# A change to a kernel

A Trainium2 kernel in raw Bass. Each change is traced through the code before it is run; then its result is given, and at the end why.

## The reference

~~~python
import numpy as np
import jax
import jax.numpy as jnp
def _softmax(x, axis=-1):
    return jax.nn.softmax(x, axis=axis)
def _gelu(x):
    return jax.nn.gelu(x, approximate=True)
def _silu(x):
    return jax.nn.silu(x)
def _sigmoid(x):
    return jax.nn.sigmoid(x)
def _layernorm(x, axis=-1, eps=1e-05):
    m = jnp.mean(x, axis=axis, keepdims=True)
    v = jnp.var(x, axis=axis, keepdims=True)
    return (x - m) / jnp.sqrt(v + eps)
def _scatter_add(tgt, idx, src, axis=0):
    return tgt.at[idx].add(src)
def _segment_sum(src, seg, n):
    return jax.ops.segment_sum(src, seg, n)
kernel_name = 'mk_seq_postln_d1_jaxref_r8_4d5402'
def setup_inputs(seed: int=0):
    np.random.seed(seed)
    _w = jnp.asarray
    def _L0_attn_setup():
        import jax, jax.numpy as jnp
        import numpy as np
        import math
        D_MODEL = 128
        D_STATE = 128
        D_CONV = 4
        EXPAND = 2
        HEADDIM = 64
        NGROUPS = 1
        D_INNER = EXPAND * D_MODEL
        NHEADS = D_INNER // HEADDIM
        CONV_DIM = D_INNER + 2 * NGROUPS * D_STATE
        D_IN_PROJ = 2 * D_INNER + 2 * NGROUPS * D_STATE + NHEADS
        EPS = 1e-05
        BATCH, SEQLEN = (2, 128)
        DT_MIN, DT_MAX, DT_FLOOR = (0.001, 0.1, 0.0001)
        key = jax.random.key(seed)
        ks = jax.random.split(key, 8)
        x = jax.random.normal(ks[0], (BATCH, SEQLEN, D_MODEL), jnp.float32)
        Win = jax.random.normal(ks[1], (D_IN_PROJ, D_MODEL), jnp.float32) / math.sqrt(D_MODEL)
        conv_w = jax.random.normal(ks[2], (CONV_DIM, D_CONV), jnp.float32) / math.sqrt(D_CONV)
        conv_b = jnp.zeros((CONV_DIM,), jnp.float32)
        dt = jnp.exp(jax.random.uniform(ks[3], (NHEADS,)) * (math.log(DT_MAX) - math.log(DT_MIN)) + math.log(DT_MIN))
        dt = jnp.clip(dt, DT_FLOOR)
        dt_bias = dt + jnp.log(-jnp.expm1(-dt))
        A_log = jnp.log(jax.random.uniform(ks[4], (NHEADS,), minval=1.0, maxval=16.0))
        D = jnp.ones((NHEADS,), jnp.float32)
        norm_w = jnp.ones((D_INNER,), jnp.float32)
        Wout = jax.random.normal(ks[5], (D_MODEL, D_INNER), jnp.float32) / math.sqrt(D_INNER)
        return dict(x=x, Win=Win, conv_w=conv_w, conv_b=conv_b, dt_bias=dt_bias, A_log=A_log, D=D, norm_w=norm_w, Wout=Wout)
    _L0_attn_in = _L0_attn_setup()
    def _L0_ffn_setup():
        import jax, jax.numpy as jnp
        import numpy as np
        E = 8
        TOP_K = 2
        D = 128
        DFF = 4 * D
        key = jax.random.key(seed)
        ks = jax.random.split(key, 6)
        b, s = (4, 128)
        x = jax.random.normal(ks[0], (b, s, D), dtype=jnp.float32)
        centroids = jax.random.normal(ks[1], (E, D), dtype=jnp.float32)
        W1 = jax.random.normal(ks[2], (E, D, DFF), dtype=jnp.float32) * (1.0 / np.sqrt(D))
        b1 = jax.random.normal(ks[3], (E, DFF), dtype=jnp.float32) * 0.01
        W2 = jax.random.normal(ks[4], (E, DFF, D), dtype=jnp.float32) * (1.0 / np.sqrt(DFF))
        b2 = jax.random.normal(ks[5], (E, D), dtype=jnp.float32) * 0.01
        return {'x': x, 'centroids': centroids, 'W1': W1, 'b1': b1, 'W2': W2, 'b2': b2}
    _L0_ffn_in = _L0_ffn_setup()
    _d = {'L0_attn_x': _L0_attn_in['x'], 'L0_attn_Win': _L0_attn_in['Win'], 'L0_attn_conv_w': _L0_attn_in['conv_w'], 'L0_attn_conv_b': _L0_attn_in['conv_b'], 'L0_attn_dt_bias': _L0_attn_in['dt_bias'], 'L0_attn_A_log': _L0_attn_in['A_log'], 'L0_attn_D': _L0_attn_in['D'], 'L0_attn_norm_w': _L0_attn_in['norm_w'], 'L0_attn_Wout': _L0_attn_in['Wout'], 'L0_ffn_centroids': _L0_ffn_in['centroids'], 'L0_ffn_W1': _L0_ffn_in['W1'], 'L0_ffn_b1': _L0_ffn_in['b1'], 'L0_ffn_W2': _L0_ffn_in['W2'], 'L0_ffn_b2': _L0_ffn_in['b2']}
    _x0 = _d['L0_attn_x']
    _d['L0_attn_x'] = jax.random.normal(jax.random.fold_in(jax.random.key(seed), 1), (16, 512, 128), dtype=_x0.dtype)
    del _x0
    return _d
def reference(L0_attn_x, L0_attn_Win, L0_attn_conv_w, L0_attn_conv_b, L0_attn_dt_bias, L0_attn_A_log, L0_attn_D, L0_attn_norm_w, L0_attn_Wout, L0_ffn_centroids, L0_ffn_W1, L0_ffn_b1, L0_ffn_W2, L0_ffn_b2):
    def _L0_attn_ref(x, Win, conv_w, conv_b, dt_bias, A_log, D, norm_w, Wout):
        import jax, jax.numpy as jnp
        import numpy as np
        import math
        D_MODEL = 128
        D_STATE = 128
        D_CONV = 4
        EXPAND = 2
        HEADDIM = 64
        NGROUPS = 1
        D_INNER = EXPAND * D_MODEL
        NHEADS = D_INNER // HEADDIM
        CONV_DIM = D_INNER + 2 * NGROUPS * D_STATE
        D_IN_PROJ = 2 * D_INNER + 2 * NGROUPS * D_STATE + NHEADS
        EPS = 1e-05
        BATCH, SEQLEN = (2, 128)
        DT_MIN, DT_MAX, DT_FLOOR = (0.001, 0.1, 0.0001)
        b, l, _ = x.shape
        zxbcdt = x @ Win.T
        z = zxbcdt[..., :D_INNER]
        xBC = zxbcdt[..., D_INNER:D_INNER + CONV_DIM]
        dt = zxbcdt[..., D_INNER + CONV_DIM:]
        xBC = jnp.transpose(xBC, (0, 2, 1))
        xBC = jax.lax.conv_general_dilated(xBC, conv_w[:, None, :], window_strides=(1,), padding=[(D_CONV - 1, 0)], feature_group_count=CONV_DIM, dimension_numbers=('NCH', 'OIH', 'NCH'))
        xBC = xBC + conv_b[None, :, None]
        xBC = jnp.transpose(xBC, (0, 2, 1))
        xBC = jax.nn.silu(xBC)
        x_ssm = xBC[..., :D_INNER].reshape(b, l, NHEADS, HEADDIM)
        Bm = xBC[..., D_INNER:D_INNER + D_STATE]
        Cm = xBC[..., D_INNER + D_STATE:]
        A = -jnp.exp(A_log)
        dtp = jax.nn.softplus(dt + dt_bias)
        dA = jnp.exp(dtp * A)
        def step(h, inp):
            dA_t, dt_t, x_t, B_t, C_t = inp
            dBx = (dt_t[:, :, None] * x_t)[..., None] * B_t[:, None, None, :]
            h = dA_t[:, :, None, None] * h + dBx
            y = jnp.einsum('bn,bhpn->bhp', C_t, h) + D[None, :, None] * x_t
            return (h, y)
        h0 = jnp.zeros((b, NHEADS, HEADDIM, D_STATE), x.dtype)
        xs = (jnp.moveaxis(dA, 1, 0), jnp.moveaxis(dtp, 1, 0), jnp.moveaxis(x_ssm, 1, 0), jnp.moveaxis(Bm, 1, 0), jnp.moveaxis(Cm, 1, 0))
        _, ys = jax.lax.scan(step, h0, xs)
        y = jnp.moveaxis(ys, 0, 1).reshape(b, l, D_INNER)
        yn = y * jax.lax.rsqrt(jnp.mean(y * y, axis=-1, keepdims=True) + EPS) * norm_w
        y = yn * jax.nn.silu(z)
        return y @ Wout.T
    def _L0_ffn_ref(x, centroids, W1, b1, W2, b2):
        import jax, jax.numpy as jnp
        import numpy as np
        E = 8
        TOP_K = 2
        D = 128
        DFF = 4 * D
        b, s, d = x.shape
        u = x.reshape(b * s, d)
        n = u.shape[0]
        gates = jax.nn.sigmoid(u @ centroids.T)
        if TOP_K < E:
            topk_vals, topk_idx = jax.lax.top_k(gates, TOP_K)
            mask = jnp.zeros_like(gates).at[jnp.arange(n)[:, None], topk_idx].set(topk_vals)
            gates = mask / jnp.sum(mask, axis=-1, keepdims=True)
        h = jax.nn.gelu(jnp.einsum('nd,edf->enf', u, W1) + b1[:, None, :], approximate=False)
        outs = jnp.einsum('enf,efd->end', h, W2) + b2[:, None, :]
        out = jnp.einsum('ne,end->nd', gates, outs)
        return out.reshape(b, s, d)
    x = L0_attn_x
    x = _layernorm(x + _L0_attn_ref(x, L0_attn_Win, L0_attn_conv_w, L0_attn_conv_b, L0_attn_dt_bias, L0_attn_A_log, L0_attn_D, L0_attn_norm_w, L0_attn_Wout), axis=-1)
    x = _layernorm(x + _L0_ffn_ref(x, L0_ffn_centroids, L0_ffn_W1, L0_ffn_b1, L0_ffn_W2, L0_ffn_b2), axis=-1)
    return x
_drawn_inputs = setup_inputs
def setup_inputs(seed=0):
    import zlib
    import numpy as np
    out = dict(_drawn_inputs(seed))
    spreads = {'L0_attn_conv_b': (0.0, 0.1), 'L0_attn_D': (1.0, 0.2), 'L0_attn_norm_w': (1.0, 0.2)}
    factors = {'L0_ffn_b1': 8.0, 'L0_ffn_b2': 8.0}
    for name, (base, spread) in spreads.items():
        noise = np.random.default_rng([zlib.crc32(name.encode()), seed]).standard_normal(out[name].shape)
        drawn = base * np.exp(spread * noise) if base else spread * noise
        out[name] = jnp.asarray(drawn.astype(out[name].dtype))
    for name, factor in factors.items():
        out[name] = (out[name] * factor).astype(out[name].dtype)
    return out
~~~

## The kernel

This version passes the check below. Parts that the changes do not touch are left out, as marked.

~~~python
from contextlib import ExitStack
import concourse.bass as bass
from concourse import mybir
from concourse.alu_op_type import AluOpType as ALU
F32 = mybir.dt.float32
BF16 = mybir.dt.bfloat16
I32 = mybir.dt.int32
U32 = mybir.dt.uint32
ACT = mybir.ActivationFunctionType
AX_X = mybir.AxisListType.X
P = 128
SEQS, TOKS = 16, 512
NC = TOKS // P
H, HD = 4, 64
DI = H * HD
CC = DI // P
XC = CC + 2
TAPS = 4
E, FF = 8, 512
FB = FF // P
EPS = 1e-5
PADN = 96
TOKENS = SEQS * TOKS
ROW = P + 2
REGION = TOKENS + P
TILES = 2 * TOKENS // P + E
SPARE = E * REGION
LOG_TERMS = (13, 11, 9, 7, 5, 3)
SP_STEPS = 13
LN_STEPS = 2
GATE_STEPS = 6
G0 = 2
POS_STEPS = 4
FIN_STEPS = 3
ON_POOL = 1
FIN = 4
# ... lines 37 to 40 left out
        self.par = off % 2
        self.use = half + off // 2
    def plus(self, d):
        return Seq(self.half, self.off + d)
def wait(eng, sem, value):
    if not isinstance(value, int) or value > 0:
        eng.wait_ge(sem, value)
def build(nc, t, out):
    ctx = ExitStack()
    with ctx:
        def sb(name, shape, dt=F32):
            return ctx.enter_context(nc.sbuf_tensor(name, shape, dt))
        def bank(name):
            return ctx.enter_context(nc.psum_tensor(name, [P, 512], F32))
        def sem(name):
            return ctx.enter_context(nc.semaphore(name))
        sorted_rows = nc.dram_tensor("sorted_rows", [SPARE + E * P, ROW], F32, kind="Internal").ap()
        moe_rows = nc.dram_tensor("moe_rows", [2 * TOKENS, P], F32, kind="Internal").ap()
# ... lines 59 to 73 left out
        ident = sb("ident", [P, P])
        upto = sb("upto", [P, P])
        after = sb("after", [P, P])
# ... lines 77 to 91 left out
        xD = [sb(f"xD{i}", [P, CC, TOKS]) for i in range(2)]
        vals = sb("vals", [P, SEQS, 5, NC * H])
        cur = [sb(f"cur{i}", [P, 5, NC * H]) for i in range(2)]
        lhsA = [sb(f"lhsA{i}", [P, H, P]) for i in range(2)]
        L = [sb(f"L{i}", [P, H, P]) for i in range(2)]
        Gm = sb("Gm", [P, NC, P])
        M = [sb(f"M{i}", [P, H, P]) for i in range(2)]
# ... lines 99 to 135 left out
        RING = 8
        xs = [sb(f"xs{i}", [P, ROW]) for i in range(RING)]
        sT = Btok
        w1e = [M[i][:, :, :].rearrange("p h s -> p (h s)") for i in range(2)]
        hT = L
        b2e = [lhsA[i // 2][:, i % 2, :] for i in range(4)]
        ye = [yv[i // 2][:, i % 2, :] for i in range(4)]
        land = ([Gm[:, :, :], uT[:, :].rearrange("p (c d) -> p c d", c=NC)]
                + [big[:, k, :].rearrange("p (c d) -> p c d", c=NC)
# ... lines 145 to 160 left out
        pl = [bank(f"pl{i}") for i in range(2)]
        p4 = bank("p4")
        p5 = bank("p5")
        p6 = bank("p6")
# ... lines 165 to 169 left out
        const_ready = sem("const_ready")
# ... lines 171 to 173 left out
        xres_in = [sem(f"xres_in{i}") for i in range(2)]
        names_pe = ("xT_psum", "dt_psum", "proj_psum", "z_psum", "sums_psum", "diff_psum", "G_psum",
                    "tr_psum", "off_psum", "y_psum", "state_psum", "ss_psum", "out_psum", "uT_psum",
                    "logit_psum", "rank_psum")
        (xT_psum, dt_psum, proj_psum, z_psum, sums_psum, diff_psum, G_psum, tr_psum, off_psum, y_psum,
         state_psum, ss_psum, out_psum, uT_psum, logit_psum, rank_psum) = [sem(n) for n in names_pe]
        names_act = ("xT_ready", "abs_done", "ev_ready", "L_ready", "tap0_done", "Btok_ready", "sq_done", "cur_ready",
                     "uT_ready", "rowB_ready", "eg_ready", "decays_ready", "xc_ready", "sz_ready",
                     "xD_ready")
        (xT_ready, abs_done, ev_ready, L_ready, tap0_done, Btok_ready, sq_done, cur_ready, uT_ready, rowB_ready,
         eg_ready, decays_ready, xc_ready, sz_ready, xD_ready) = [sem(n) for n in names_act]
        names_dve = ("x1_ready", "Gm_ready", "M_ready", "Xdt_ready", "v_ready", "yv_ready", "state_ready",
                     "sp_step", "a_ready", "tap_done", "conv_done", "carried_ready", "ln_step", "ve_ready", "shift_ready",
                     "u_ready", "gate_step", "chosen_ready", "ms_ready", "pos_step", "rank_read",
                     "slot_ready")
        (x1_ready, Gm_ready, M_ready, Xdt_ready, v_ready, yv_ready, state_ready, sp_step, a_ready,
         tap_done, conv_done, carried_ready, ln_step, ve_ready, shift_ready, u_ready, gate_step, chosen_ready,
         ms_ready, pos_step, rank_read, slot_ready) = [sem(n) for n in names_dve]
        names_pool = ("lhsA_ready", "Xdd_ready", "decayed_ready", "g_ready", "rms_ready", "rstd_ready")
        (lhsA_ready, Xdd_ready, decayed_ready, g_ready, rms_ready, rstd_ready) = [sem(n) for n in names_pool]
        scattered = [[sem(f"scattered_{'AB'[k]}{i}") for k in range(2)] for i in range(2)]
        table_step = sem("table_step")
        table_ready = sem("table_ready")
# ... lines 197 to 208 left out
            sem(n) for n in ("moe_sum", "fin_step", "fve_ready", "frs_ready", "fnb_ready", "fout_ready")]
        W_LOADS = 11
        MOE_W_LOADS = 3
        CONSTS = 4
        def wait_apart(eng, sem, value):
            if not isinstance(value, int):
                value = eng.to_reg(value)
            eng.wait_ge(const_ready, CONSTS)
            eng.wait_ge(sem, value)
        block = ctx.enter_context(nc.Block())
# ... lines 219 to 221 left out
        def tokens(ap, n=H):
            return ap.rearrange("p (c h) -> p c h", h=n)
        def per_head(ap, c):
            return ap[:, c * H:(c + 1) * H].unsqueeze(2).broadcast_to([P, H, HD])
        def heads(ap):
            return ap.rearrange("p (h d) -> p h d", h=H)
        def is_last(s, k):
            return isinstance(s.n, int) and s.n > SEQS - 1 - k
        def slots(eng, slot_fn):
            for k in range(-1, SEQS + 1):
                slot_fn(Seq(0, k), 0 <= k < SEQS, k < SEQS - 1, k > 0)
# ... lines 233 to 294 left out
        def _(pe):
            def project_block(q, k):
                if k == 0:
                    wait(pe, sz_ready, CC * (q.n - 1) + 1)
                else:
                    wait(pe, conv_done, XC * q.n + k - 1)
                pe.matmul(pj[k % 2][:, :], w_xbc[:, k * P:(k + 1) * P], xT[:, q.n, :],
                          start=True, stop=True).then_inc(proj_psum, 1)
            def z_block(q, k):
                if k > 0:
                    wait(pe, carried_ready, (NC - 1) * q.n)
                else:
                    pe.wait_ge(conv_done, XC * q.n + 3)
                pe.matmul((pj[0], p6)[k][:, :], w_z[:, k * P:(k + 1) * P], xT[:, q.n, :],
                          start=True, stop=True).then_inc(z_psum, 1)
            def exponents(n, c):
                pe.wait_ge(lhsA_ready, n + 1)
                wait(pe, M_ready, n - 1)
                for h in range(H):
                    mm = pe.matmul(pl[c % 2][:, h * P:(h + 1) * P], lhsA[c % 2][:, h, :], upto[:, :],
                                   start=True, stop=True)
                mm.then_inc(diff_psum, 1)
            def enter_x(q):
                pe.wait_ge(x_in[q], 16)
                wait(pe, xT_ready, q - 1)
                for c in range(NC):
                    mm = pe.transpose((p5, p7)[q % 2][:, c * P:(c + 1) * P], land[q][:, c, :], ident[:, :])
                mm.then_inc(xT_psum, 1)
            def enter_dt(q):
                pe.wait_ge(xT_ready, q + 1)
                o, first = (p6, 0) if q < G0 else (pl[1], G0)
                for c in range(NC):
                    at = ((q - first) * NC + c) * H
                    mm = pe.matmul(o[:, at:at + PADN], xT[:, q, c * P:(c + 1) * P], w_dt[:, :],
                                   start=True, stop=True, skip_group_check=True)
                mm.then_inc(dt_psum, 1)
            def sums(lo, hi, masks, done):
                for k, mask in enumerate(masks):
                    w = (hi - lo) * NC * H
                    mm = pe.matmul(p4[:, k * w:(k + 1) * w], mask[:, :], vals[:, lo:hi, 1, :],
                                   start=True, stop=True, skip_group_check=True)
                mm.then_inc(sums_psum, 1)
            def enter_all():
# ... lines 338 to 347 left out
                for k in range(2, SEQS):
# ... lines 349 to 351 left out
                    if k == 4:
                        pe.wait_ge(a_ready, 1)
                        sums(0, G0, (upto, after, ones), 1)
                        project_block(q, 2)
                    elif k == 6:
                        exponents(0, 0)
                        project_block(q, 3)
                    elif k == 10:
                        z_block(q, 0)
                enter_dt(SEQS - 1)
                pe.wait_ge(v_ready, 1)
                z_block(q, 1)
                inner_products(q)
            def inner_products(q):
                pe.wait_ge(xc_ready, XC * (q.n + 1))
                wait(pe, ms_ready, q.n)
                for c in range(NC):
                    tok = slice(c * P, (c + 1) * P)
                    mm = pe.matmul(p7[:, tok], xc[q.par][:, CC, tok], xc[q.par][:, CC + 1, tok],
                                   start=True, stop=True)
                mm.then_inc(G_psum, 1)
            def slot_pe(s, scan, project, route):
# ... lines 374 to 377 left out
                for c in range(NC):
                    tok = slice(c * P, (c + 1) * P)
                    n = NC * s.n + c
                    if scan and (c + 1 < NC or project):
                        if not route and c == 0:
                            pe.wait_ge(v_ready, 2)
                        exponents(n + 1, c + 1)
                    if scan:
                        pe.wait_ge(Xdt_ready, n) if not isinstance(n, int) or n > 0 else None
                        wait(pe, Btok_ready, (NC - 1) * s.n + c)
                        if c == 0:
                            wait(pe, x1_ready, NC * s.n)
# ... lines 390 to 394 left out
                        if c > 0:
                            pe.wait_ge(state_ready, (NC - 1) * s.n + c)
                            pe.matmul(p6[:, 0:DI], xc[s.par][:, CC + 1, tok], state[(c - 1) % 2][:, :],
                                      start=True, stop=True).then_inc(off_psum, 1)
                    if project:
                        project_block(q, c)
                    if scan:
                        pe.wait_ge(M_ready, n + 1)
                        pe.wait_ge(Xdt_ready, n + 1)
                        if c > 0:
# ... lines 405 to 416 left out
                        if c + 1 < NC:
# ... lines 418 to 421 left out
                            pe.matmul(p6[:, DI:2 * DI], Btok[c % 2][:, :], Xdd[c % 2][:, :],
                                      start=True, stop=True).then_inc(state_psum, 1)
                    if route and c == 1:
                        pe.wait_ge(u_ready, NC * (r.n + 1))
                        wait(pe, rank_read, r.n)
                        if isinstance(r.n, int) and r.n == 0:
                            pe.wait_ge(decays_ready, 3)
                        for k in range(NC):
                            mm = pe.transpose(p4[:, k * P:(k + 1) * P], rowA[r.par][:, k, 0:P], ident[:, :])
                        mm.then_inc(uT_psum, 1)
                    if not route and c == 1:
                        pe.wait_ge(a_ready, 2)
                        pe.wait_ge(decays_ready, 1)
                        sums(G0, SEQS, (upto, after), 2)
                    if not route and c == 2:
                        pe.wait_ge(decays_ready, 2)
                        sums(G0, SEQS, (ones,), 3)
                    if route and c == 2:
                        pe.wait_ge(uT_ready, r.n + 1)
                        for k in range(NC):
                            mm = pe.matmul(p4[:, k * PADN:(k + 1) * PADN], uT[:, k * P:(k + 1) * P],
                                           w_gate[:, :], start=True, stop=True)
                        mm.then_inc(logit_psum, 1)
                if project:
                    z_block(q, 0)
# ... lines 447 to 523 left out
        def _(act):
# ... lines 525 to 532 left out
            def exp_exponents(n, c):
                act.wait_ge(diff_psum, n + 1)
                act.activation(pl[c % 2][:, :], pl[c % 2][:, :], ACT.Exp).then_inc(L_ready, 1)
            def enter_x(q):
                act.wait_ge(xT_psum, q + 1)
                act.copy(xT[:, q, :], (p5, p7)[q % 2][:, :]).then_inc(xT_ready, 1)
            def enter_dt(g, lo, hi):
                w = (hi - lo) * NC * H
                act.wait_ge(v_ready, g + 1)
                act.activation(ev[:, 0:w], v[:, 0:w], ACT.Abs).then_inc(abs_done, 1)
                act.wait_ge(abs_done, g + 1)
                act.activation(ev[:, 0:w], ev[:, 0:w], ACT.Exp, scale=-1.0).then_inc(ev_ready, 1)
            def decay(done, lo, hi, first, last):
                act.wait_ge(sums_psum, done)
                act.activation(vals[:, lo:hi, first:last, :],
                               p4[:, 0:(last - first) * (hi - lo) * NC * H].rearrange(
                                   "p (k n e) -> p n k e", k=last - first, e=NC * H),
                               ACT.Exp).then_inc(decays_ready, 1)
            def set_current(q):
                wait(act, Xdt_ready, NC * (q.n - 1))
                wait(act, Xdd_ready, (NC - 1) * (q.n - 1))
                wait(act, lhsA_ready, NC * (q.n - 1))
                wait(act, decayed_ready, (NC - 2) * (q.n - 1))
                wait(act, carried_ready, (NC - 1) * (q.n - 1))
                if isinstance(q.n, int) and q.n <= G0:
                    act.wait_ge(a_ready, 1 if q.n < G0 else 2)
                    act.wait_ge(decays_ready, 1 if q.n < G0 else 3)
                act.copy(cur[q.par][:, :, :], vals[:, q.n, :, :]).then_inc(cur_ready, 1)
            def tap0(q, c):
                act.wait_ge(proj_psum, XC * q.n + c + 1)
                wait(act, xc_ready, XC * (q.n - 1) + c + 1)
                act.activation(acc[:, c, :], pj[c % 2][:, :], ACT.Identity, bias=conv_b[:, c:c + 1],
                               scale=conv_w[:, c, TAPS - 1:TAPS]).then_inc(tap0_done, 1)
            def activate(q, k):
                act.wait_ge(conv_done, XC * q.n + k + 1)
                wait(act, y_psum, NC * (q.n - 1))
                act.activation(xc[q.par][:, k, :], acc[:, k, :], ACT.Silu).then_inc(xc_ready, 1)
# ... lines 570 to 578 left out
            def enter_all():
# ... lines 580 to 590 left out
                enter_x(5)
                tap0(q, 2)
                enter_x(6)
                exp_exponents(0, 0)
                tap0(q, 3)
                for k in range(7, 13):
                    enter_x(k)
                activate(q, 0)
                activate(q, 1)
# ... lines 600 to 614 left out
            def slot_act(s, scan, project, route):
# ... lines 616 to 619 left out
                for c in range(NC):
# ... lines 621 to 637 left out
                        tap0(q, c)
                    if project and c == 1:
                        set_current(q)
                    if not route and c == 2:
                        decay(2, G0, SEQS, 2, 4)
                    if not route and c == 3:
                        decay(3, G0, SEQS, 4, 5)
# ... lines 645 to 701 left out
        def _(dve):
            def chain(s, base):
                count = [base]
                def link(ins, apart=False):
                    count[0] = count[0] + 1
                    ins.then_inc(s, 1)
                    if apart:
                        wait_apart(dve, s, count[0])
                    else:
                        dve.wait_ge(s, count[0])
                return link
            link = chain(const_step, 1)
            dve.memset(w_dt[:, :], 0.0).then_inc(padding_zero, 1)
            dve.memset(w_gate[:, :], 0.0).then_inc(padding_zero, 1)
            dve.memset(ones[:, :], 1.0).then_inc(const_ready, 1)
            dve.memset(ones_b[:, :], 1.0).then_inc(const_ready, 1)
            dve.memset(neg_half[:, :], -0.5).then_inc(const_ready, 1)
            dve.wait_ge(w_in, 16 * W_LOADS)
            dve.wait_ge(const_step, 1)
# ... lines 721 to 724 left out
            def tap(q, k, j):
                done = (TAPS - 2) * (XC * q.n + k)
                if j == 1:
                    dve.wait_ge(tap0_done, XC * q.n + k + 1)
                else:
                    dve.wait_ge(tap_done, done + j - 1)
                ins = dve.scalar_tensor_tensor(
                    out=acc[:, k, j:TOKS], in0=pj[k % 2][:, 0:TOKS - j],
                    scalar=conv_w[:, k, TAPS - 1 - j:TAPS - j], in1=acc[:, k, j:TOKS],
                    op0=ALU.mult, op1=ALU.add)
                if j < TAPS - 1:
                    ins.then_inc(tap_done, 1)
                else:
                    ins.then_inc(conv_done, 1)
            def enter_dt(g, lo, hi):
                o = (p6, pl[1])[g]
                seqs, w = hi - lo, (hi - lo) * NC * H
                dve.wait_ge(dt_psum, hi)
                dve.tensor_tensor(tokens(v[:, 0:w]), tokens(o[:, 0:w]),
                                  dt_bias[:, :].unsqueeze(1).broadcast_to([P, seqs * NC, H]),
                                  ALU.add).then_inc(v_ready, 1)
            def softplus(g, lo, hi):
# ... lines 747 to 764 left out
                for k in range(lo, hi):
                    ins = dve.tensor_tensor(tokens(vals[:, k, 1, :]), tokens(vals[:, k, 0, :]),
                                            neg_a[:, :].unsqueeze(1).broadcast_to([P, NC, H]), ALU.mult)
                ins.then_inc(a_ready, 1)
            def mask_chunk(s, c):
                n = NC * s.n + c
                dve.wait_ge(Gm_ready, s.n + 1)
                dve.wait_ge(L_ready, n + 1)
                wait(dve, y_psum, n - 1)
                dve.tensor_tensor(M[c % 2][:, :, :], pl[c % 2][:, :].rearrange("p (h t) -> p h t", h=H),
                                  Gm[:, c, :].unsqueeze(1).broadcast_to([P, H, P]),
                                  ALU.mult).then_inc(M_ready, 1)
            def take_ranks(r):
                dve.wait_ge(rank_psum, r.n + 1)
                dve.tensor_tensor(rows[:, :, :], p4[:, 0:NC * E].rearrange("p (c e) -> p c e", e=E),
                                  next_row[:, :].unsqueeze(1).broadcast_to([P, NC, E]), ALU.add)
                dve.tensor_tensor(gsum[:, :], top[:, :, 0], top[:, :, 1], ALU.add).then_inc(pos_step, 1)
                dve.wait_ge(pos_step, POS_STEPS * r.n + 1)
                dve.tensor_tensor(next_row[:, :], p4[:, NC * E:(NC + 1) * E], next_row[:, :],
                                  ALU.add).then_inc(rank_read, 1)
# ... lines 785 to 811 left out
            def statistics(s):
# ... lines 813 to 821 left out
                dve.wait_ge(ln_step, LN_STEPS * s.n + 2)
                dve.tensor_scalar(ve[:, :], mv[:, :, 1], EPS, None, ALU.add).then_inc(ve_ready, 1)
            def slot_dve(s, scan, project, route):
                q, r = s.plus(1), s.plus(-1)
                if project and not scan:
                    enter_dt(0, 0, G0)
                    softplus(0, 0, G0)
                    for k in range(XC):
                        for j in range(1, TAPS):
                            tap(q, k, j)
                    enter_dt(1, G0, SEQS)
# ... lines 833 to 842 left out
                for c in range(NC):
# ... lines 844 to 860 left out
                    if route and c == 1:
                        dve.wait_ge(rstd_ready, r.n + 1)
                        dve.scalar_tensor_tensor(out=shift[:, :], in0=mv[:, :, 0], scalar=-1.0,
                                                 in1=rstd[:, :], op0=ALU.mult,
                                                 op1=ALU.mult).then_inc(shift_ready, 1)
                    if scan and c + 1 < NC:
                        mask_chunk(s, c + 1)
                    if project and c > 0:
                        tap(q, c - 1, 2)
                    if project and c > 0:
                        tap(q, c - 1, 3)
# ... lines 872 to 1034 left out
        def _(pool):
            NCONST = [0]
            def step(ins):
                NCONST[0] += 1
                ins.then_inc(pool_const, 1)
                pool.wait_ge(pool_const, NCONST[0])
            step(pool.memset(ident[:, :], 0.0))
            step(pool.affine_select(out=ident[:, :], in_=ident[:, :], compare_op=ALU.not_equal, fill=1.0,
                                    base=0, pattern=[[-1, P]], channel_multiplier=1))
            step(pool.memset(upto[:, :], 0.0))
            step(pool.affine_select(out=upto[:, :], in_=upto[:, :], compare_op=ALU.is_gt, fill=1.0,
                                    base=0, pattern=[[-1, P]], channel_multiplier=1))
            step(pool.memset(after[:, :], 0.0))
# ... lines 1048 to 1062 left out
            step(pool.memset(pad_tile[:, :], 0.0))
            pool.iota(pad_tile[:, P:P + 1].bitcast(I32), pattern=[[0, 1]], base=2 * TOKENS,
                      channel_multiplier=1).then_inc(const_ready, 1)
            def expand(n, c, dA):
                wait(pool, diff_psum, n - 1)
                pool.tensor_tensor(lhsA[c % 2][:, :, :], after[:, :].unsqueeze(1).broadcast_to([P, H, P]),
                                   dA[:, (c % NC) * H:(c % NC + 1) * H].unsqueeze(2).broadcast_to([P, H, P]),
                                   ALU.mult).then_inc(lhsA_ready, 1)
            def gate_y(s, c):
                n = NC * s.n + c
                pool.wait_ge(yv_ready, n + 1)
                pool.wait_ge(sz_ready, CC * (s.n + 1))
                wait(pool, out_psum, s.n)
                pool.tensor_tensor(gt[:, :, c * P:(c + 1) * P], yv[c % 2][:, :, :],
                                   sz[s.par][:, :, c * P:(c + 1) * P], ALU.mult).then_inc(g_ready, 1)
            def scatter(q, c, k):
                if (c, k) == (0, 0):
                    wait_apart(pool, slot_ready, q.n + 1)
                pool.indirect_dma_start(
                    out=sorted_rows[:, :],
                    out_offset=bass.IndirectOffsetOnAxis(slot[q.par][:, c, k:k + 1], 0),
                    in_=(rowA, rowB)[k][q.par][:, c, :], in_offset=None).then_inc(scattered[q.par][k], 16)
            def decay_state(s, c):
                pool.wait_ge(state_ready, (NC - 1) * s.n + c)
                pool.tensor_tensor(heads(decayed[:, :]), heads(state[(c - 1) % 2][:, :]),
                                   per_head(cur[s.par][:, 4, :], c), ALU.mult).then_inc(decayed_ready, 1)
            def decay_x(s, c):
                pool.wait_ge(Xdt_ready, NC * s.n + c + 1)
                wait(pool, state_psum, (NC - 1) * s.n + c - 1)
                pool.tensor_tensor(heads(Xdd[c % 2][:, :]), heads(Xdt[c % 2][:, :]),
                                   per_head(cur[s.par][:, 3, :], c), ALU.mult).then_inc(Xdd_ready, 1)
            def slot_pool(s, scan, project, route):
                q, r = s.plus(1), s.plus(-1)
                old = s.plus(-2)
                scatters = not (isinstance(s.n, int) and s.n < 2)
                n = NC * s.n
                if project and not scan:
                    pool.wait_ge(a_ready, 1)
                    for c in range(3):
                        expand(c, c, vals[:, 0, 1, :])
                    return
                if scan:
                    pool.wait_ge(cur_ready, s.n + 1)
                    decay_x(s, 0)
                if route:
                    pool.wait_ge(ve_ready, r.n + 1)
                    pool.tensor_tensor(rstd[:, :], ve[:, :], neg_half[:, :], ALU.pow).then_inc(rstd_ready, 1)
                if scan:
                    decay_state(s, 1)
                    decay_x(s, 1)
                    expand(n + 3, 3, cur[s.par][:, 1, :])
                    gate_y(s, 0)
                if scatters:
                    scatter(old, 0, 0)
                if scan:
                    decay_state(s, 2)
                    decay_x(s, 2)
                if project:
                    pool.wait_ge(cur_ready, q.n + 1)
                    expand(n + 4, 4, cur[q.par][:, 1, :])
                if scan:
                    gate_y(s, 1)
                if scatters:
                    scatter(old, 1, 0)
                    scatter(old, 2, 0)
                if project:
                    expand(n + 5, 5, cur[q.par][:, 1, :])
                if scan:
                    gate_y(s, 2)
                if scatters:
                    scatter(old, 3, 0)
                    scatter(old, 0, 1)
                if scan:
                    gate_y(s, NC - 1)
                    pool.wait_ge(ms_ready, s.n + 1)
                    if not (isinstance(s.n, int) and s.n < 1):
                        pool.wait_ge(x1_ready, NC * s.n)
                    pool.tensor_tensor(rms[:, :], ms[:, :], neg_half[:, :], ALU.pow).then_inc(rms_ready, 1)
                if project:
                    expand(n + 6, 6, cur[q.par][:, 1, :])
                if scatters:
                    for c in range(1, NC):
                        scatter(old, c, 1)
            slots(pool, slot_pool)
            for k in range(2):
# ... lines 1148 to 1179 left out
def kernel(L0_attn_x, L0_attn_Win, L0_attn_conv_w, L0_attn_conv_b, L0_attn_dt_bias, L0_attn_A_log,
# ... lines 1181 to 1185 left out
    def arr(x):
        return np.ascontiguousarray(x)
# ... lines 1188 to 1207 left out
    t = {n: nc.dram_tensor(f"in_{n}", a.shape, mybir.dt.from_np(a.dtype), kind="ExternalInput").ap()
         for n, a in arrays.items()}
    out = nc.dram_tensor("out_0", [SEQS, TOKS, P], F32, kind="ExternalOutput").ap()
# ... lines 1211 to 1214 left out
~~~

## The check

Each version is built for the chip and then run in the instruction-level simulator with its race detector on. The run must end, and the outputs must be finite and agree with the reference within bounds. A version can fail by a data race, a semaphore race, a deadlock, NaN or inf, wrong values, a read of memory that it has not written, or a refusal by the build. The simulator fills memory that was never written with NaN and refuses most reads of bytes that still belong to an earlier tile.

## Change 1, to the kernel above

~~~diff
--- before.py
+++ after.py
@@ -30,6 +30,9 @@
 LN_STEPS = 2
 GATE_STEPS = 6
 G0 = 2
+Q = 32
+KS = 3 * Q
+NH = NC * H
 POS_STEPS = 4
 FIN_STEPS = 3
 ON_POOL = 1
@@ -92,7 +95,14 @@
         xD = [sb(f"xD{i}", [P, CC, TOKS]) for i in range(2)]
         vals = sb("vals", [P, SEQS, 5, NC * H])
         cur = [sb(f"cur{i}", [P, 5, NC * H]) for i in range(2)]
-        lhsA = [sb(f"lhsA{i}", [P, H, P]) for i in range(2)]
+        parts = sb("parts", [P, SEQS, KS], BF16)
+        rest = sb("rest", [P, SEQS, NH])
+        S = [sb(f"S{i}", [KS, P], BF16) for i in range(2)]
+        pick_t = sb("pick_t", [KS, NH, P], BF16)
+        pick_s = sb("pick_s", [KS, NC, H * P], BF16)
+        which = sb("which", [KS, NH])
+        ident_b = sb("ident_b", [P, P], BF16)
+        b2e_mem = sb("b2e_mem", [P, 4, P])
         L = [sb(f"L{i}", [P, H, P]) for i in range(2)]
         Gm = sb("Gm", [P, NC, P])
         M = [sb(f"M{i}", [P, H, P]) for i in range(2)]
@@ -138,7 +148,7 @@
         sT = Btok
         w1e = [M[i][:, :, :].rearrange("p h s -> p (h s)") for i in range(2)]
         hT = L
-        b2e = [lhsA[i // 2][:, i % 2, :] for i in range(4)]
+        b2e = [b2e_mem[:, i, :] for i in range(4)]
         ye = [yv[i // 2][:, i % 2, :] for i in range(4)]
         land = ([Gm[:, :, :], uT[:, :].rearrange("p (c d) -> p c d", c=NC)]
                 + [big[:, k, :].rearrange("p (c d) -> p c d", c=NC)
@@ -174,23 +184,23 @@
         xres_in = [sem(f"xres_in{i}") for i in range(2)]
         names_pe = ("xT_psum", "dt_psum", "proj_psum", "z_psum", "sums_psum", "diff_psum", "G_psum",
                     "tr_psum", "off_psum", "y_psum", "state_psum", "ss_psum", "out_psum", "uT_psum",
-                    "logit_psum", "rank_psum")
+                    "logit_psum", "rank_psum", "S_psum")
         (xT_psum, dt_psum, proj_psum, z_psum, sums_psum, diff_psum, G_psum, tr_psum, off_psum, y_psum,
-         state_psum, ss_psum, out_psum, uT_psum, logit_psum, rank_psum) = [sem(n) for n in names_pe]
-        names_act = ("xT_ready", "abs_done", "ev_ready", "L_ready", "tap0_done", "Btok_ready", "sq_done", "cur_ready",
+         state_psum, ss_psum, out_psum, uT_psum, logit_psum, rank_psum, S_psum) = [sem(n) for n in names_pe]
+        names_act = ("xT_ready", "abs_done", "ev_ready", "L_ready", "tap0_done", "Btok_ready", "sq_done", "cur_ready", "S_ready",
                      "uT_ready", "rowB_ready", "eg_ready", "decays_ready", "xc_ready", "sz_ready",
                      "xD_ready")
-        (xT_ready, abs_done, ev_ready, L_ready, tap0_done, Btok_ready, sq_done, cur_ready, uT_ready, rowB_ready,
+        (xT_ready, abs_done, ev_ready, L_ready, tap0_done, Btok_ready, sq_done, cur_ready, S_ready, uT_ready, rowB_ready,
          eg_ready, decays_ready, xc_ready, sz_ready, xD_ready) = [sem(n) for n in names_act]
         names_dve = ("x1_ready", "Gm_ready", "M_ready", "Xdt_ready", "v_ready", "yv_ready", "state_ready",
                      "sp_step", "a_ready", "tap_done", "conv_done", "carried_ready", "ln_step", "ve_ready", "shift_ready",
                      "u_ready", "gate_step", "chosen_ready", "ms_ready", "pos_step", "rank_read",
-                     "slot_ready")
+                     "slot_ready", "parts_ready", "split_step")
         (x1_ready, Gm_ready, M_ready, Xdt_ready, v_ready, yv_ready, state_ready, sp_step, a_ready,
          tap_done, conv_done, carried_ready, ln_step, ve_ready, shift_ready, u_ready, gate_step, chosen_ready,
-         ms_ready, pos_step, rank_read, slot_ready) = [sem(n) for n in names_dve]
-        names_pool = ("lhsA_ready", "Xdd_ready", "decayed_ready", "g_ready", "rms_ready", "rstd_ready")
-        (lhsA_ready, Xdd_ready, decayed_ready, g_ready, rms_ready, rstd_ready) = [sem(n) for n in names_pool]
+         ms_ready, pos_step, rank_read, slot_ready, parts_ready, split_step) = [sem(n) for n in names_dve]
+        names_pool = ("picks_made", "Xdd_ready", "decayed_ready", "g_ready", "rms_ready", "rstd_ready")
+        (picks_made, Xdd_ready, decayed_ready, g_ready, rms_ready, rstd_ready) = [sem(n) for n in names_pool]
         scattered = [[sem(f"scattered_{'AB'[k]}{i}") for k in range(2)] for i in range(2)]
         table_step = sem("table_step")
         table_ready = sem("table_ready")
@@ -209,7 +219,7 @@
             sem(n) for n in ("moe_sum", "fin_step", "fve_ready", "frs_ready", "fnb_ready", "fout_ready")]
         W_LOADS = 11
         MOE_W_LOADS = 3
-        CONSTS = 4
+        CONSTS = 5
         def wait_apart(eng, sem, value):
             if not isinstance(value, int):
                 value = eng.to_reg(value)
@@ -307,12 +317,18 @@
                     pe.wait_ge(conv_done, XC * q.n + 3)
                 pe.matmul((pj[0], p6)[k][:, :], w_z[:, k * P:(k + 1) * P], xT[:, q.n, :],
                           start=True, stop=True).then_inc(z_psum, 1)
-            def exponents(n, c):
-                pe.wait_ge(lhsA_ready, n + 1)
+            def turn_parts(q, o):
+                pe.matmul(o, parts[:, q.n, :], ident_b[:, :], start=True, stop=True).then_inc(S_psum, 1)
+            def exponents(q, c):
+                n = NC * q.n + c
+                if c == 0:
+                    pe.wait_ge(S_ready, q.n + 1)
                 wait(pe, M_ready, n - 1)
+                pe.matmul(pl[c % 2][:, :], S[q.par][:, :], pick_s[:, c, :], start=True, stop=False,
+                          skip_group_check=True)
                 for h in range(H):
-                    mm = pe.matmul(pl[c % 2][:, h * P:(h + 1) * P], lhsA[c % 2][:, h, :], upto[:, :],
-                                   start=True, stop=True)
+                    mm = pe.matmul(pl[c % 2][:, h * P:(h + 1) * P], pick_t[:, c * H + h, :], S[q.par][:, :],
+                                   start=False, stop=True, skip_group_check=True)
                 mm.then_inc(diff_psum, 1)
             def enter_x(q):
                 pe.wait_ge(x_in[q], 16)
@@ -354,12 +370,17 @@
                         sums(0, G0, (upto, after, ones), 1)
                         project_block(q, 2)
                     elif k == 6:
-                        exponents(0, 0)
+                        pe.wait_ge(parts_ready, 1)
+                        pe.wait_ge(v_ready, 1)
+                        turn_parts(q, p6[0:KS, P:2 * P])
                         project_block(q, 3)
+                    elif k == 8:
+                        pe.wait_ge(picks_made, 1)
+                        exponents(q, 0)
                     elif k == 10:
                         z_block(q, 0)
                 enter_dt(SEQS - 1)
-                pe.wait_ge(v_ready, 1)
+                pe.wait_ge(S_ready, 1)
                 z_block(q, 1)
                 inner_products(q)
             def inner_products(q):
@@ -381,7 +402,7 @@
                     if scan and (c + 1 < NC or project):
                         if not route and c == 0:
                             pe.wait_ge(v_ready, 2)
-                        exponents(n + 1, c + 1)
+                        exponents(s if c + 1 < NC else q, (c + 1) % NC)
                     if scan:
                         pe.wait_ge(Xdt_ready, n) if not isinstance(n, int) or n > 0 else None
                         wait(pe, Btok_ready, (NC - 1) * s.n + c)
@@ -398,6 +419,13 @@
                                       start=True, stop=True).then_inc(off_psum, 1)
                     if project:
                         project_block(q, c)
+                    if project and c == 1:
+                        if q.n == G0:
+                            pe.wait_ge(parts_ready, 2)
+                            pe.wait_ge(decays_ready, 3)
+                        if route:
+                            wait(pe, rank_read, r.n)
+                        turn_parts(q, p4[0:KS, 0:P])
                     if scan:
                         pe.wait_ge(M_ready, n + 1)
                         pe.wait_ge(Xdt_ready, n + 1)
@@ -424,6 +452,8 @@
                     if route and c == 1:
                         pe.wait_ge(u_ready, NC * (r.n + 1))
                         wait(pe, rank_read, r.n)
+                        if project:
+                            pe.wait_ge(S_ready, q.n + 1)
                         if isinstance(r.n, int) and r.n == 0:
                             pe.wait_ge(decays_ready, 3)
                         for k in range(NC):
@@ -432,9 +462,12 @@
                     if not route and c == 1:
                         pe.wait_ge(a_ready, 2)
                         pe.wait_ge(decays_ready, 1)
+                        pe.wait_ge(parts_ready, 1)
+                        pe.wait_ge(S_ready, 2)
                         sums(G0, SEQS, (upto, after), 2)
                     if not route and c == 2:
                         pe.wait_ge(decays_ready, 2)
+                        pe.wait_ge(parts_ready, 2)
                         sums(G0, SEQS, (ones,), 3)
                     if route and c == 2:
                         pe.wait_ge(uT_ready, r.n + 1)
@@ -551,13 +584,16 @@
             def set_current(q):
                 wait(act, Xdt_ready, NC * (q.n - 1))
                 wait(act, Xdd_ready, (NC - 1) * (q.n - 1))
-                wait(act, lhsA_ready, NC * (q.n - 1))
                 wait(act, decayed_ready, (NC - 2) * (q.n - 1))
                 wait(act, carried_ready, (NC - 1) * (q.n - 1))
                 if isinstance(q.n, int) and q.n <= G0:
                     act.wait_ge(a_ready, 1 if q.n < G0 else 2)
                     act.wait_ge(decays_ready, 1 if q.n < G0 else 3)
                 act.copy(cur[q.par][:, :, :], vals[:, q.n, :, :]).then_inc(cur_ready, 1)
+            def keep_parts(q, o):
+                act.wait_ge(S_psum, q.n + 1)
+                wait(act, diff_psum, NC * (q.n - 1))
+                act.copy(S[q.par][:, :], o).then_inc(S_ready, 1)
             def tap0(q, c):
                 act.wait_ge(proj_psum, XC * q.n + c + 1)
                 wait(act, xc_ready, XC * (q.n - 1) + c + 1)
@@ -591,9 +627,12 @@
                 enter_x(5)
                 tap0(q, 2)
                 enter_x(6)
+                keep_parts(q, p6[0:KS, P:2 * P])
+                tap0(q, 3)
+                enter_x(7)
+                enter_x(8)
                 exp_exponents(0, 0)
-                tap0(q, 3)
-                for k in range(7, 13):
+                for k in range(9, 13):
                     enter_x(k)
                 activate(q, 0)
                 activate(q, 1)
@@ -638,6 +677,7 @@
                         tap0(q, c)
                     if project and c == 1:
                         set_current(q)
+                        keep_parts(q, p4[0:KS, 0:P])
                     if not route and c == 2:
                         decay(2, G0, SEQS, 2, 4)
                     if not route and c == 3:
@@ -713,6 +753,7 @@
             link = chain(const_step, 1)
             dve.memset(w_dt[:, :], 0.0).then_inc(padding_zero, 1)
             dve.memset(w_gate[:, :], 0.0).then_inc(padding_zero, 1)
+            dve.memset(parts[:, :, :], 0.0).then_inc(const_ready, 1)
             dve.memset(ones[:, :], 1.0).then_inc(const_ready, 1)
             dve.memset(ones_b[:, :], 1.0).then_inc(const_ready, 1)
             dve.memset(neg_half[:, :], -0.5).then_inc(const_ready, 1)
@@ -766,14 +807,25 @@
                     ins = dve.tensor_tensor(tokens(vals[:, k, 1, :]), tokens(vals[:, k, 0, :]),
                                             neg_a[:, :].unsqueeze(1).broadcast_to([P, NC, H]), ALU.mult)
                 ins.then_inc(a_ready, 1)
+            def split(g, lo, hi):
+                sums = p4[:, 0:(hi - lo) * NH].rearrange("p (n e) -> p n e", e=NH)
+                high, mid, low = (parts[:, lo:hi, Q * k:Q * k + NH] for k in range(3))
+                link = chain(split_step, 3 * g)
+                dve.wait_ge(sums_psum, g + 1)
+                dve.wait_ge(decays_ready, g + 1)
+                link(dve.tensor_copy(high, sums))
+                link(dve.tensor_tensor(rest[:, lo:hi, :], sums, high, ALU.subtract))
+                link(dve.tensor_copy(mid, rest[:, lo:hi, :]))
+                dve.tensor_tensor(low, rest[:, lo:hi, :], mid, ALU.subtract).then_inc(parts_ready, 1)
             def mask_chunk(s, c):
                 n = NC * s.n + c
                 dve.wait_ge(Gm_ready, s.n + 1)
                 dve.wait_ge(L_ready, n + 1)
                 wait(dve, y_psum, n - 1)
-                dve.tensor_tensor(M[c % 2][:, :, :], pl[c % 2][:, :].rearrange("p (h t) -> p h t", h=H),
-                                  Gm[:, c, :].unsqueeze(1).broadcast_to([P, H, P]),
-                                  ALU.mult).then_inc(M_ready, 1)
+                dve.scalar_tensor_tensor(
+                    out=M[c % 2][:, :, :], in0=pl[c % 2][:, :].rearrange("p (h t) -> p h t", h=H), scalar=1.0,
+                    in1=Gm[:, c, :].unsqueeze(1).broadcast_to([P, H, P]), op0=ALU.min,
+                    op1=ALU.mult).then_inc(M_ready, 1)
             def take_ranks(r):
                 dve.wait_ge(rank_psum, r.n + 1)
                 dve.tensor_tensor(rows[:, :, :], p4[:, 0:NC * E].rearrange("p (c e) -> p c e", e=E),
@@ -826,7 +878,10 @@
                 if project and not scan:
                     enter_dt(0, 0, G0)
                     softplus(0, 0, G0)
-                    for k in range(XC):
+                    for j in range(1, TAPS):
+                        tap(q, 0, j)
+                    split(0, 0, G0)
+                    for k in range(1, XC):
                         for j in range(1, TAPS):
                             tap(q, k, j)
                     enter_dt(1, G0, SEQS)
@@ -865,6 +920,8 @@
                                                  op1=ALU.mult).then_inc(shift_ready, 1)
                     if scan and c + 1 < NC:
                         mask_chunk(s, c + 1)
+                    if not route and c == 2:
+                        split(1, G0, SEQS)
                     if project and c > 0:
                         tap(q, c - 1, 2)
                     if project and c > 0:
@@ -1041,6 +1098,7 @@
             step(pool.memset(ident[:, :], 0.0))
             step(pool.affine_select(out=ident[:, :], in_=ident[:, :], compare_op=ALU.not_equal, fill=1.0,
                                     base=0, pattern=[[-1, P]], channel_multiplier=1))
+            step(pool.tensor_copy(ident_b[:, :], ident[:, :]))
             step(pool.memset(upto[:, :], 0.0))
             step(pool.affine_select(out=upto[:, :], in_=upto[:, :], compare_op=ALU.is_gt, fill=1.0,
                                     base=0, pattern=[[-1, P]], channel_multiplier=1))
@@ -1063,11 +1121,13 @@
             step(pool.memset(pad_tile[:, :], 0.0))
             pool.iota(pad_tile[:, P:P + 1].bitcast(I32), pattern=[[0, 1]], base=2 * TOKENS,
                       channel_multiplier=1).then_inc(const_ready, 1)
-            def expand(n, c, dA):
-                wait(pool, diff_psum, n - 1)
-                pool.tensor_tensor(lhsA[c % 2][:, :, :], after[:, :].unsqueeze(1).broadcast_to([P, H, P]),
-                                   dA[:, (c % NC) * H:(c % NC + 1) * H].unsqueeze(2).broadcast_to([P, H, P]),
-                                   ALU.mult).then_inc(lhsA_ready, 1)
+            def make_picks():
+                step(pool.tensor_tensor(which[:, :], ident[0:KS, 0:NH], ident[0:KS, Q:Q + NH], ALU.add))
+                step(pool.tensor_tensor(which[:, :], which[:, :], ident[0:KS, 2 * Q:2 * Q + NH], ALU.add))
+                step(pool.tensor_copy(pick_t[:, :, :], which[:, :].unsqueeze(2).broadcast_to([KS, NH, P])))
+                pool.tensor_scalar(pick_s[:, :, :].rearrange("p c x -> p (c x)"),
+                                   pick_t[:, :, :].rearrange("p e x -> p (e x)"), -1.0, 0.0, ALU.mult,
+                                   ALU.add).then_inc(picks_made, 1)
             def gate_y(s, c):
                 n = NC * s.n + c
                 pool.wait_ge(yv_ready, n + 1)
@@ -1095,11 +1155,8 @@
                 q, r = s.plus(1), s.plus(-1)
                 old = s.plus(-2)
                 scatters = not (isinstance(s.n, int) and s.n < 2)
-                n = NC * s.n
                 if project and not scan:
-                    pool.wait_ge(a_ready, 1)
-                    for c in range(3):
-                        expand(c, c, vals[:, 0, 1, :])
+                    make_picks()
                     return
                 if scan:
                     pool.wait_ge(cur_ready, s.n + 1)
@@ -1110,38 +1167,26 @@
                 if scan:
                     decay_state(s, 1)
                     decay_x(s, 1)
-                    expand(n + 3, 3, cur[s.par][:, 1, :])
                     gate_y(s, 0)
+                    decay_state(s, 2)
+                    decay_x(s, 2)
+                    gate_y(s, 1)
                 if scatters:
                     scatter(old, 0, 0)
-                if scan:
-                    decay_state(s, 2)
-                    decay_x(s, 2)
-                if project:
-                    pool.wait_ge(cur_ready, q.n + 1)
-                    expand(n + 4, 4, cur[q.par][:, 1, :])
-                if scan:
-                    gate_y(s, 1)
-                if scatters:
                     scatter(old, 1, 0)
-                    scatter(old, 2, 0)
-                if project:
-                    expand(n + 5, 5, cur[q.par][:, 1, :])
                 if scan:
                     gate_y(s, 2)
                 if scatters:
+                    scatter(old, 2, 0)
                     scatter(old, 3, 0)
-                    scatter(old, 0, 1)
                 if scan:
                     gate_y(s, NC - 1)
                     pool.wait_ge(ms_ready, s.n + 1)
-                    if not (isinstance(s.n, int) and s.n < 1):
+                    if s.n > 0:
                         pool.wait_ge(x1_ready, NC * s.n)
                     pool.tensor_tensor(rms[:, :], ms[:, :], neg_half[:, :], ALU.pow).then_inc(rms_ready, 1)
-                if project:
-                    expand(n + 6, 6, cur[q.par][:, 1, :])
                 if scatters:
-                    for c in range(1, NC):
+                    for c in range(NC):
                         scatter(old, c, 1)
             slots(pool, slot_pool)
             for k in range(2):
~~~

### Trace

1. The hunks, in order.
- Constants: `Q = 32`, `KS = 96`, `NH = 16`.
- SBUF: `lhsA` goes. `parts`, `rest`, `S`, `pick_t`, `pick_s`, `which`, `ident_b` and `b2e_mem` come, and `b2e` moves to `b2e_mem`.
- Semaphores: `S_psum`, `S_ready`, `parts_ready`, `split_step` and `picks_made` are added, `lhsA_ready` is removed, and `CONSTS` goes from 4 to 5.
- PE: `turn_parts` writes p6 or p4. `exponents` becomes one bf16 matmul over 512 columns plus four adding ones. New waits stand around `sums` and the `uT` transposes.
- ACT: `keep_parts` is added and the entry order shifts.
- DVE: a memset of `parts`, `split`, and a `min` in `mask_chunk`.
- Pool: the `ident_b` copy and `make_picks` are added, `expand` is removed, and scatters are reordered.

2. Algebra of `exponents`. The affine select on `upto` keeps 0 where p - j > 0 and fills 1 elsewhere, so `upto`[p,j] = 1 for p <= j. `sums` therefore puts the inclusive cumulative sum C in the first w columns of p4. The old product gave the sum over s < k <= t, which is C[t] - C[s] for t >= s. The new first matmul has `S` stationary and `pick_s` = -which moving, giving -C[s] in row s for all four heads. The four others have `pick_t` stationary and `S` moving, giving +C[t]. `which`[k,e] is 1 at k = e, 32+e and 64+e, matching `Q * k:Q * k + NH`. The indices agree for c = 0 (columns 0..3) and c = 3 (columns 12..15).

3. Are the rows between the parts defined? Rows 16..31, 48..63 and 80..95 of `S` come from columns that `split` never writes. `dve.memset(parts[:, :, :], 0.0)` fills them, so no NaN meets a zero weight.

4. Accumulation flags. The 512-column matmul has `start=True, stop=False`; the next four have `start=False`. The Trainium skill's PSUM page says the first clears the bank's bits and sets those of its columns, so the later ones add. All of them cover 128 partitions and one 2 KiB bank.

5. For t < s, C[t] - C[s] is positive and `ACT.Exp` may give large values, possibly inf. Does inf * 0 appear? `op0=ALU.min` with 1.0 comes before `op1=ALU.mult` with `Gm`, so an inf becomes 1 and the masked product stays 0. For t >= s the value is at most 1 apart from rounding. An inf could stand in `pl` only as an intermediate; the stated check asks for finite outputs.

6. Precision. `high` is bf16 of C, `rest` = C - high, `mid` is bf16 of that, and `low` is the remainder: three 8-bit significands, about fp32. Multiplying bf16 parts by 1 is exact, and the skill gives fp32 accumulation. The copy from PSUM to bf16 `S` changes nothing.

7. Semaphore numbers in `split`. The g = 0 links reach 1, 2, 3; the g = 1 base is 3, and they reach 4, 5, 6. Each same-engine read-after-write has its wait. `decays_ready >= g + 1` keeps ACT's read of p4 apart from DVE's.

8. Entry, PE against ACT and DVE. PE k = 4 issues `sums` and then block 2 after `conv_done` 1. DVE now does taps of block 0, giving `conv_done` 1, before `split(0)`. PE k = 6 waits `parts_ready` 1 and turns into p6 columns 128..255. The dt results there end at 28 + 96 = 124, and their read is covered by `v_ready` 1. ACT does `enter_x(6)`, `keep_parts`, `tap0(q, 3)`, `enter_x(7)`, `enter_x(8)`, then exp 0. PE at k = 8 needs `xT_ready` 8 for its dt, which `enter_x(7)` supplies, then `S_ready` 1 and `picks_made` 1. No cycle shows. `decay(1, ...)` must precede `keep_parts` on ACT; that call is in left-out lines, and nothing printed contradicts it.

9. `z_block(q, 1)` overwrites p6. Its wait changed from `v_ready` 1 to `S_ready` 1. `S_ready` follows `turn_parts`, which itself waited `v_ready` 1, so both readers are covered.

10. Slot 0. At c = 1, `turn_parts` for sequence 1 writes p4. The old sums there were read by ACT's first decay and by `split(0)`; `parts_ready` 1, met at entry, implies both. `keep_parts` gives `S_ready` 2, and `sums(G0, SEQS, (upto, after), 2)` waits for exactly that. The sums fill 2 * 224 = 448 columns.

11. Could slot 0 deadlock at c = 2? DVE `split(1)` needs `sums_psum` 2 from PE c = 1, and `decays_ready` 2 from ACT after `tap0(q, 2)`. That tap needs `conv_done` 4 + 1 = 5, which DVE made at c = 1. PE waits `parts_ready` 2 only at the end of c = 2, just before `(ones,)` overwrites p4. The printed order is acyclic.

12. Slot 1: q.n = 2 waits `parts_ready` 2 and `decays_ready` 3, so p4 is free and the parts exist. A middle slot s = 7: `rank_read` 6 frees p4, the turn runs, then `S_ready` 9 is awaited before the `uT` transposes. That `rank_read` wait now precedes the y matmul of c = 1. The place of `take_ranks` is left out, so no cycle can be asserted. In slot 15 `project` is false, so there is no turn and no `S_ready` wait.

13. Reuse of `S`. `keep_parts` for q waits `diff_psum` 4 * (q - 1), which is the last exponent group of q - 2. For q = 2 that is 4. In slot 14, c = 3 reads `S[15 % 2]` after `S_ready` 16. Reuse of `pl` keeps `M_ready` n - 1, and `pl[1]` first waits `v_ready` 2.

14. `CONSTS`. DVE now has four increments (parts, ones, ones_b, neg_half) and Pool's iota one: 5, consistent. The `ident_b` step shifts later `pool_const` values by one, and `make_picks` adds three. PE's own constant wait is left out, and it must cover `ident_b` before k = 6, because `picks_made` is awaited only at k = 8. This stays open without being a finding.

15. Removed `expand`. Its `a_ready`, `diff_psum` and second `cur_ready` waits served only `lhsA`. `set_current` drops the `lhsA_ready` wait, and no Pool code still reads `cur` row 1. `decay_x` and `decay_state` still wait on `cur_ready` through slot start. PE's matmul on `upto` at k = 4 came before any `lhsA_ready` wait, so it never depended on it.

16. Pool reorder. `gate_y(s, 1)` moves ahead of the scatters. `scatter(old, 0, 0)` is still first and carries the `slot_ready` wait. Four scatters per k remain, so 64 per semaphore. `if s.n > 0` is safe because `slots` passes Python integers.

17. Operands. Bf16 sits on both sides of each new matmul, with K = 96 in `exponents` and K = 128 in `turn_parts`, from partition 0, and outputs at partition 0. Pool touches only SBUF. Space grows by 3072 + 1024 + 512 + 4096 + 4096 + 64 + 256 + 2048 - 4096 = 11072 bytes a partition. The total cannot be formed from the printed lines.

18. Weighing. No printed line yields a certain fault. What remains rests on unseen lines: the `pool_const` wait, the place of `decay(1, ...)`, and space. The riskiest new access is `turn_parts` into shared p4, closed by `parts_ready`/`decays_ready`/`rank_read` before it and `S_ready` after it. The forecast is a pass.

Verdict before the run: it passes the check (chance of passing: 75 in 100).

### Result

The version produced NaN or inf.

~~~text
NonfiniteError: dt.float32@pl0_set:[[512, 128], [1, 512]]_acted has 127 nonfinite elements, 0.19378662109375%
~~~

## Trying a fix

The message names `pl0_set`, which had been `_acted`: 127 nonfinite elements, 0.19378662109375% of 128 * 512. Step 5 named the possible inf but let it pass as an intermediate. `exponents` now gives C[t] - C[s] at every pair. C falls with t, so a pair t < s gets a positive exponent, and `act.activation(pl[c % 2][:, :], pl[c % 2][:, :], ACT.Exp)` overflows before `op0=ALU.min` in `mask_chunk` can act. The old product of `lhsA` and `upto` gave 0 there; its replacement set the fault off. A repair has to make those exponents nonpositive before `Exp`. The old product shows `after`[s,t] = 1 exactly for s > t, so one more term in the PSUM sum, `ident_b` against a scaled `after`, does it without another pass over the bank or a new semaphore. All chunks use `exponents`.

~~~diff
--- before.py
+++ after.py
@@ -103,4 +103,5 @@
         which = sb("which", [KS, NH])
         ident_b = sb("ident_b", [P, P], BF16)
+        hide = sb("hide", [P, P], BF16)
         b2e_mem = sb("b2e_mem", [P, 4, P])
         L = [sb(f"L{i}", [P, H, P]) for i in range(2)]
@@ -328,4 +329,6 @@
                           skip_group_check=True)
                 for h in range(H):
+                    pe.matmul(pl[c % 2][:, h * P:(h + 1) * P], ident_b[:, :], hide[:, :],
+                              start=False, stop=False, skip_group_check=True)
                     mm = pe.matmul(pl[c % 2][:, h * P:(h + 1) * P], pick_t[:, c * H + h, :], S[q.par][:, :],
                                    start=False, stop=True, skip_group_check=True)
@@ -1123,4 +1126,5 @@
                       channel_multiplier=1).then_inc(const_ready, 1)
             def make_picks():
+                step(pool.tensor_scalar(hide[:, :], after[:, :], -30000.0, 0.0, ALU.mult, ALU.add))
                 step(pool.tensor_tensor(which[:, :], ident[0:KS, 0:NH], ident[0:KS, Q:Q + NH], ALU.add))
                 step(pool.tensor_tensor(which[:, :], which[:, :], ident[0:KS, 2 * Q:2 * Q + NH], ALU.add))
~~~

Pairs t < s get about -30000, so `Exp` gives 0 and the masked product stays 0; pairs t >= s get exactly 0 added. `hide` is complete before `picks_made`, which PE awaits before the first `exponents`. The last matmul still raises `diff_psum`, so the counts stand. `hide` takes 256 bytes a partition, and the space total rests on left-out lines. A second fault later in the slots may have been hidden, such as an order around p4. Chance of passing: 80 in 100.

The patched version passed the check.

The run confirms that the masked term ahead of `Exp` clears the message; the patched version was not run on a chip. The patch cures the fault. "without another pass over the bank" is false: the four added matmuls together write all 512 columns once more, extra PE work for each chunk. "A repair has to make those exponents nonpositive" is too strict: keeping them below the overflow point of `Exp`, about 88.7, is enough for finite values. The fill of `after` is in left-out lines and was inferred from the old product. The `ALU.min` in `mask_chunk` could likely go.

## Why change 1 failed

The failure is the "NaN or inf" of the check's list, and the message's `_acted` shows where it is judged: the simulator examines the result of `act.activation`, even when a later instruction would clamp or mask it. Before the change the exponent of a masked pair was an empty sum, so exp gave 1 and `Gm` removed it.

On a chip the failing version is likely harmless (not run). Its inf would become 1, the same value the old kernel had there from exp(0), before `Gm` masks it.

The trace in hindsight. Step 5 had the mechanism: "`ACT.Exp` may give large values, possibly inf". It then closed the point because `min` precedes `mult` and because "the stated check asks for finite outputs". It assumed that only outputs are examined, although the check also lists "NaN or inf" among the failures without limiting it to outputs. It also left the size of the difference uncomputed.

The printed reference bears on that size: `minval=1.0, maxval=16.0` for |A|, softplus of a roughly unit-variance projection plus a negative `dt_bias`, and 128-token chunks make differences past 88.7, where an fp32 exp overflows, plausible for the fastest head. The clamp itself was a sign that large values were expected, and it sits one instruction after the write.

Step 18 then named `turn_parts` into p4 as the riskiest access and did not carry step 5 forward. Recounted, the 11072 bytes, the 448 columns and the semaphore values of steps 7, 10, 12 and 13 hold.

To carry over. When a masked exponent is rewritten as a difference of running sums, bound the difference on the masked side before the exp; a clamp or mask after the exp does not keep inf out of the exp's own output, which this checker inspects.
